# A change to a kernel

A Trainium2 kernel in raw Bass. Each change is traced through the code before it is run; then its result is given, and at the end why.

## The inputs

From the reference program:

~~~python
kernel_name = 'mk_flamingo_gated_d1_seqx_r8_75d11d'
~~~

The reference program's inputs, by name, type and shape:

~~~text
x: float32 [4, 512, 128]
ctx_1024: float32 [4, 77, 128]
mask_BxS2_bk0: bool [4, 77]
g_xattn: float32 [1]
g_ffn: float32 [1]
L0_xattn_W_Q: float32 [128, 128]
L0_xattn_b_Q: float32 [128]
L0_xattn_W_K: float32 [128, 128]
L0_xattn_b_K: float32 [128]
L0_xattn_W_V: float32 [128, 128]
L0_xattn_b_V: float32 [128]
L0_xattn_W_O: float32 [128, 128]
L0_xattn_b_O: float32 [128]
L0_ffn_Wr: float32 [128, 8]
L0_ffn_Wg: float32 [8, 128, 64]
L0_ffn_Wu: float32 [8, 128, 64]
L0_ffn_Wd: float32 [8, 64, 128]
L0_ffn_Sg: float32 [128, 128]
L0_ffn_Su: float32 [128, 128]
L0_ffn_Sd: float32 [128, 128]
L0_ffn_expert_bias: float32 [8]
~~~

## The kernel

This version passes the check below. Parts that the changes do not touch are left out, as marked.

~~~python
from contextlib import ExitStack
import concourse.bass as bass
from concourse import mybir
F32 = mybir.dt.float32
F32R = mybir.dt.float32r
U8 = mybir.dt.uint8
ALU = mybir.AluOpType
ACT = mybir.ActivationFunctionType
AX = mybir.AxisListType
P = 128
B = 4
S = 512
D = 128
NT = S // P
H = 16
DH = D // H
LK = 77
G = 4
HG = H // G
GR = HG * DH
TERMS = 3
KR = TERMS * GR
# ... lines 23 to 25 left out
NC = 5
CH = 2 * NC
GS = 436
E = 8
FE = 64
EC = E * FE // P
FC = EC + 1
EPS = 1e-5
QB = 3
# ... lines 35 to 42 stand in the diff
    return min(P, HALF - P * c)
def kx_parts(half, c):
    parts = []
    if P * c < GK:
        parts.append((2 * half, 2 * half * GS + P * c))
# ... lines 48 to 53 stand in the diff
    def maxima(b, steps=range(3 * NT)):
# ... lines 55 to 69 stand in the diff
          w_r, w_g, w_u, w_d, s_g, s_u, s_d, e_bias, out):
    with ExitStack() as stack:
        def sb(name, shape, dt=F32):
# ... lines 73 to 75 left out
        def sem(name):
            return stack.enter_context(nc.semaphore(name))
        X = sb("X", [P, B, NT, D])
        XR = sb("XR", [P, B, NT, D])
        CTX = sb("CTX", [LK, B, D])
# ... lines 81 to 86 left out
        WGU = sb("WGU", [D, 2, FC * P])
        WD = sb("WD", [P, FC, D])
        ID = sb("ID", [P, P])
        NEG_HALF = sb("NEG_HALF", [P, NT]); EULER = sb("EULER", [P, NT])
        RANK = sb("RANK", [P, E])
        WKX = sb("WKX", [D, G, TERMS, GR])
# ... lines 93 to 101 left out
        SELE = sb("SELE", [2 * E, E, FE], F32R)
        WGUH = sb("WGUH", [D, 2, FC * P], F32R); WGUL = sb("WGUL", [D, 2, FC * P], F32R)
        WRX = sb("WRX", [D, 2, E], F32R)
        WDG = sb("WDG", [P, FC, D])
# ... lines 106 to 108 left out
        AI = sb("AI", [LK, B, 2, LK])
        CT = sb("CT", [D, B, 2, LK])
        ST1 = sb("ST1", [P, B, NT, 6]); MV1 = sb("MV1", [P, B, NT, 2])
        VE1 = sb("VE1", [P, B, NT]); RS1 = sb("RS1", [P, B, NT])
        XN = sb("XN", [P, 2, NT, D]); XNT = sb("XNT", [D, 2, S])
        QH = sb("QH", [D, 2, S], F32R); QL = sb("QL", [D, 2, S], F32R)
        QX = sb("QX", [KR + MR, QB, G, S], F32R)
        KF = sb("KF", [KR, 2, G, LK]); KS = sb("KS", [KR, 2, G, LK], F32R)
        KX = sb("KX", [KR + MR, QB, G * GS], F32R)
        VF = sb("VF", [LK, 2, 2, D // 2])
        VRH = sb("VRH", [LK, 2, 4, D // 2], F32R); VRL = sb("VRL", [LK, 2, 2, D // 2], F32R)
        VBD = sb("VBD", [P, QB, NC, 2, P])
        MX = sb("MX", [P, B, NT, H])
        MHL = sb("MHL", [P, B, NT, G, 2, HG], F32R)
        MT = sb("MT", [2 * H, 2, S], F32R)
        PROB = sb("PROB", [P, PR, S])
# ... lines 125 to 127 left out
        VE2 = sb("VE2", [P, B, NT]); RS2 = sb("RS2", [P, B, NT])
# ... lines 129 to 135 left out
        DM = sb("DM", [P, B, NT]); EX = sb("EX", [P, B, NT]); SM = sb("SM", [P, B, NT])
        W1 = sb("W1", [P, B, NT]); W2 = sb("W2", [P, B, NT])
        RA = sb("RA", [P, B, NT, E]); RB = sb("RB", [P, B, NT, E]); RW = sb("RW", [P, B, NT, E])
        RHL = sb("RHL", [P, B, NT, 2, E], F32R)
        RWT = sb("RWT", [2 * E, B, S], F32R)
        AR = sb("AR", [P, 2, S])
        SL, HID, OUT = XNT, PROB, XN
        dring = [ps("dring0"), ps("dring1")]
        sring = [ps("sring0"), ps("sring1")]
# ... lines 145 to 150 stand in the diff
        d_bk = sem("d_bk")
        d_q = [sem(f"d_q{b}") for b in range(B)]
        d_m = [sem(f"d_m{b}") for b in range(B)]
        d_out = [sem(f"d_out{b}") for b in range(B)]
        pool_step = sem("pool_step")
        const_ready = sem("const_ready")
        xb_ready = sem("xb_ready"); rs1_ready = sem("rs1_ready"); rs2_ready = sem("rs2_ready")
        ex_ready = sem("ex_ready"); wffn_ready = sem("wffn_ready")
        dve = sem("dve")
        prep = sem("prep")
        var1_ready = sem("var1_ready"); xn_ready = sem("xn_ready"); ql_ready = sem("ql_ready")
        ct_ready = sem("ct_ready"); ks_ready = sem("ks_ready"); vr_ready = sem("vr_ready")
        vbd_ready = sem("vbd_ready"); mhl_ready = sem("mhl_ready");
        bias_ready = sem("bias_ready")
        drained = sem("drained")
        at_ready = sem("at_ready"); x1_ready = sem("x1_ready"); var2_ready = sem("var2_ready")
        xn2_ready = sem("xn2_ready"); x2l_ready = sem("x2l_ready"); lg_ready = sem("lg_ready")
        dm_ready = sem("dm_ready"); rhl_ready = sem("rhl_ready")
        ar_ready = sem("ar_ready"); out_ready = sem("out_ready")
        wqx_ready = sem("wqx_ready"); q0h_ready = sem("q0h_ready"); q0l_ready = sem("q0l_ready")
        ct_done = sem("ct_done"); q0_done = sem("q0_done")
# ... lines 172 to 182 stand in the diff
        Q0_BANK = [sring[0], sring[1], acc[0], acc[1]]
        block = stack.enter_context(nc.Block())
        def tok(ap, b):
# ... lines 186 to 191 left out
        def _(sp):
# ... lines 193 to 201 left out
            def send_q(b):
# ... lines 203 to 206 left out
                for g in range(G):
                    rows = slice(GR * g, GR * g + GR)
                    for term, src in enumerate((QH, QH, QL)):
                        sp.dma_start(QX[GR * term:GR * term + GR, b % QB, g, :].bitcast(F32),
                                     src[rows, b % 2, :].bitcast(F32)).then_inc(d_q[b], 16)
            def send_max(b):
                if b >= QB:
                    sp.wait_ge(s_done, CH * (b - QB + 1))
                sp.wait_ge(drained, DRAIN[("mt", b)] + 1)
# ... lines 216 to 222 stand in the diff
            sp.dma_start(WGU[:, 1, EC * P:], s_u).then_inc(d_ffn, 16)
# ... lines 224 to 234 stand in the diff
            for b in range(B):
                sp.wait_ge(d_out[b], 16)
        @block.gpsimd
        def _(pool):
            steps = [0]
            def step(ins):
                steps[0] += 1
                ins.then_inc(pool_step, 1)
                pool.wait_ge(pool_step, steps[0])
# ... lines 244 to 250 left out
            def rstd(mv, ve, rs, b, ready):
                step(pool.tensor_scalar(ve[:, b], mv[:, b, :, 1], EPS, None, ALU.add))
                pool.tensor_tensor(rs[:, b], ve[:, b], NEG_HALF[:], ALU.pow).then_inc(ready, 1)
# ... lines 254 to 270 left out
            for e in range(E):
                last = pool.memset(RANK[:, e:e + 1], float(E - e))
                if e < E - 1:
                    step(last)
            last.then_inc(const_ready, 1)
            def residual_bias(b):
# ... lines 277 to 302 stand in the diff
            act.dma_start(WK[:], w_k).then_inc(d_wk, 16)
            for term in range(TERMS):
                act.dma_start(BQX[GR * term:GR * term + GR, :], b_qx).then_inc(d_bq, 16)
            nc.scalar.preload_act_table_set("natural_log_exp_and_others")
            def repeated(wx, w):
                return act.activation(wx, w[:].rearrange("p (g r) -> p g r", g=G).unsqueeze(2).to_broadcast([D, G, TERMS, GR]), ACT.Copy)
# ... lines 309 to 312 left out
            def xnt(b):
                act.wait_ge(t1_done, b + 1)
                if b == 2:
                    act.wait_ge(q0_done, G)
                if b == 3:
                    act.wait_ge(q_done, 1)
                act.activation(XNT[:, b % 2], pre[:], ACT.Copy).then_inc(xnt_ready, 1)
            def qh(b):
                act.wait_ge(q_done, b)
                if b >= 3:
                    act.wait_ge(d_q[b - 2], 16 * TERMS * G)
                act.activation(QH[:, b % 2], pre[:], ACT.Identity, bias=BQ[:]).then_inc(qh_ready, 1)
            def first_context(pair):
                act.wait_ge(ct_done, pair + 1)
                act.activation(CT[:, 2 * pair:2 * pair + 2].rearrange("p b a k -> p (b a k)"), post[:, 0:4 * LK], ACT.Copy).then_inc(ct_ready, 1)
            def first_queries(g):
                act.wait_ge(q0_done, g + 1)
                act.activation(QX[0:KR, 0, g], Q0_BANK[g][0:KR, :], ACT.Identity, bias=BQX[:, g:g + 1]).then_inc(q0h_ready, 1)
            def indicator(s):
                act.activation(KX[KR:KR + MR, s].rearrange("p (g c) -> p g c", g=G)[:, :, 0:GK]
# ... lines 333 to 348 stand in the diff
                act.activation(PROB[0:rows, n % PR], sring[n % 2][0:rows, :], ACT.Exp, scale=DH ** -0.5).then_inc(exp_ready, 1)
            def inverse(b, half):
                n = 2 * b + half
                num, den = (slice(0, 64), slice(64, P)) if half == 0 else (slice(64, P), slice(0, 64))
                act.wait_ge(pv_done, NC * (n + 1))
                act.activation(LD[num], acc[n % 2][den, :], ACT.Ln).then_inc(ln_ready, 1)
                act.wait_ge(ln_ready, n + 1)
                if n >= 2:
                    act.wait_ge(at_ready, n - 1)
                act.activation(RD[num], LD[num], ACT.Exp, scale=-1.0).then_inc(rd_ready, 1)
# ... lines 359 to 367 stand in the diff
            first_queries(0)
            first_queries(1)
            kx(0)
# ... lines 371 to 373 left out
            xnt(1)
            act.wait_ge(d_bq1, 16)
            qh(1)
            act.wait_ge(prep, PREP_MIH)
            act.activation(IND.rearrange("p (h k) -> p h k", h=H), MIH[:].unsqueeze(2).to_broadcast([2 * H, H, LK]), ACT.Copy).then_inc(ind_ready, 1)
            indicator(1)
            act.wait_ge(d_gate, 32)
            act.activation(TG[:], GATES[:], ACT.Tanh).then_inc(tanh_ready, 1)
            nc.scalar.preload_act_table_set("natural_log_exp_and_others")
# ... lines 383 to 414 stand in the diff
            def step(ins):
                steps[0] += 1
                ins.then_inc(dve, 1)
                v.wait_ge(dve, steps[0])
            def mark(ins):
                steps[0] += 1
                ins.then_inc(dve, 1)
                return steps[0]
            def stats(src, st, mv, b, ready):
# ... lines 424 to 426 left out
                for t in range(NT):
                    last = v.bn_aggr(mv[:, b, t], st[:, b, t])
# ... lines 429 to 431 left out
            def ln1_stats(b):
                v.wait_ge(d_x[b], 16)
                stats(X, ST1, MV1, b, var1_ready)
            def ln1_apply(b):
                v.wait_ge(rs1_ready, b + 1)
                if b >= 2:
                    v.wait_ge(t1_done, b - 1)
                for t in range(NT):
                    v.tensor_scalar(XN[:, b % 2, t], X[:, b, t], MV1[:, b, t, 0:1], RS1[:, b, t:t + 1],
                                    ALU.subtract, ALU.mult).then_inc(xn_ready, 1)
            def ql(b):
                v.wait_ge(q_done, b)
                v.wait_ge(qh_ready, b)
                if b >= 3:
                    v.wait_ge(d_q[b - 2], 16 * TERMS * G)
                v.scalar_tensor_tensor(QL[:, b % 2], pre[:], BQ[:], QH[:, b % 2].bitcast(F32), ALU.add, ALU.subtract).then_inc(ql_ready, 1)
# ... lines 448 to 452 left out
            def full(use):
                v.wait_ge(filled, DRAIN[use] + 1)
                return dring[DRAIN[use] % 2]
# ... lines 456 to 465 left out
            def keys_v(b):
                bank = full(("v", b))
                v.tensor_scalar(VF[:, b % 2], bank[0:LK, 0:D].rearrange("p (a c) -> p a c", a=2), VE[:, b:b + 1], None, ALU.mult).then_inc(drained, 1)
                v.wait_ge(drained, DRAIN[("v", b)] + 1)
                if b >= 2:
                    v.wait_ge(filled, DRAIN[("vr", b - 2, 2)] + 1)
                mark(v.tensor_copy(VRH[:, b % 2, 0:4:3], VF[:, b % 2]))
                step(v.tensor_copy(VRH[:, b % 2, 1:3], VE[:, b:b + 1].unsqueeze(2).to_broadcast([LK, 2, D // 2])))
                v.tensor_tensor(VRL[:, b % 2], VF[:, b % 2], VRH[:, b % 2, 0:4:3].bitcast(F32), ALU.subtract).then_inc(vr_ready, 1)
            def keys_vr(b, i):
                bank = full(("vr", b, i))
                first, last = 2 * i, min(2 * i + 2, NC)
                if i == 0 and b >= QB:
                    v.wait_ge(pv_done, CH * (b - QB + 1))
                v.tensor_tensor(VBD[:, b % QB, first:last].rearrange("p c a (t n) -> p c (a t) n", t=2),
                                bank[:, 0:(last - first) * 2 * P].rearrange("p (c q n) -> p c q n", q=4, n=P // 2),
                                BD[:, first:last].rearrange("p c h d -> p c (h d)").unsqueeze(2).to_broadcast([P, last - first, 4, P // 2]),
                                ALU.mult).then_inc(drained, 1)
            def maximum(b, n):
                bank = full(("mx", b, n))
                h0, h1 = MAXJ[n % 3]
                v.tensor_reduce(MX[:, b, n // 3, h0:h1], bank[:, 0:(h1 - h0) * LK].rearrange("p (h k) -> p h k", k=LK), AX.X, ALU.max).then_inc(drained, 1)
            def split_max(b):
                v.wait_ge(drained, DRAIN[("mx", b, 3 * NT - 1)] + 1)
                mx = MX[:, b].rearrange("p t (g r) -> p (t g) r", g=G)
                hl = MHL[:, b].rearrange("p t g m r -> p (t g) m r")
                step(v.tensor_scalar(hl[:, :, 0, :], mx, -1.0, None, ALU.mult))
                v.scalar_tensor_tensor(hl[:, :, 1, :], mx, -1.0, hl[:, :, 0, :].bitcast(F32), ALU.mult, ALU.subtract).then_inc(mhl_ready, 1)
            def max_rows(b):
                bank = full(("mt", b))
                if b == 2:
                    v.wait_ge(s_done, CH)
                if b == 3:
                    v.wait_ge(d_m[1], 16 * G)
# ... lines 500 to 507 stand in the diff
            def residual(b):
                v.wait_ge(o_done, b + 1)
                v.wait_ge(xb_ready, b + 1)
                v.tensor_tensor(XR[:, b].rearrange("p t d -> p (t d)"), post[:], XR[:, b].rearrange("p t d -> p (t d)"), ALU.add).then_inc(x1_ready, 1)
                v.wait_ge(x1_ready, b + 1)
                stats(XR, ST2, MV2, b, var2_ready)
            def ln2_apply(b):
                v.wait_ge(rs2_ready, b + 1)
                if b >= 1:
                    v.wait_ge(t2_done, b)
                for t in range(NT):
                    v.tensor_scalar(XN2[:, t], XR[:, b, t], MV2[:, b, t, 0:1], RS2[:, b, t:t + 1],
                                    ALU.subtract, ALU.mult).then_inc(xn2_ready, 1)
            def x2l(b):
                v.wait_ge(x2h_ready, b + 1)
                v.tensor_tensor(X2L[:, b], post[:], X2H[:, b].bitcast(F32), ALU.subtract).then_inc(x2l_ready, 1)
# ... lines 524 to 527 left out
            def pick(b, k, logits):
# ... lines 529 to 533 left out
            def route_pick(b):
# ... lines 535 to 544 left out
            def route_weights(b):
                v.wait_ge(ex_ready, b + 1)
                step(v.tensor_scalar(SM[:, b], EX[:, b], 1.0, None, ALU.add))
                step(v.reciprocal(W1[:, b], SM[:, b]))
                step(v.tensor_tensor(W2[:, b], EX[:, b], W1[:, b], ALU.mult))
                mark(v.tensor_tensor(RA[:, b], OH[:, b, 0], over_experts(W1[:, b]), ALU.mult))
                step(v.tensor_tensor(RB[:, b], OH[:, b, 1], over_experts(W2[:, b]), ALU.mult))
                step(v.tensor_tensor(RW[:, b], RA[:, b], RB[:, b], ALU.add))
                step(v.tensor_copy(RHL[:, b, :, 0], RW[:, b]))
                v.tensor_tensor(RHL[:, b, :, 1], RW[:, b], RHL[:, b, :, 0].bitcast(F32), ALU.subtract).then_inc(rhl_ready, 1)
            def finish_rows(b):
# ... lines 556 to 562 stand in the diff
            v.tensor_reduce(MI[KR:KR + MR], ID[KR:KR + MR, KR:KR + MR].rearrange("p (j h) -> p h j", h=HG), AX.X, ALU.add).then_inc(prep, 1)
            v.tensor_reduce(MIH[:].rearrange("p (g h) -> p g h", g=G), ID[0:2 * H, 0:2 * H].rearrange("p (g j h) -> p g h j", g=G, j=2), AX.X, ALU.add).then_inc(prep, 1)
            v.tensor_reduce(SELE0[:], ID[0:2 * E, 0:2 * E].rearrange("p (j e) -> p e j", j=2), AX.X, ALU.add).then_inc(prep, 1)
            v.tensor_copy(SEL[:], ID[0:LK, 0:LK].unsqueeze(1).to_broadcast([LK, 3, LK])).then_inc(prep, 1)
            v.wait_ge(prep, PREP_SELE0)
            v.tensor_copy(SELE[:], SELE0[:].unsqueeze(2).to_broadcast([2 * E, E, FE])).then_inc(prep, 1)
            ln1_stats(0)
# ... lines 570 to 610 left out
            keys_v(1)
            for i in range(3):
                keys_vr(1, i)
            v.wait_ge(tanh_ready, 1)
            v.wait_ge(d_att, 64)
            v.tensor_scalar(WOG[:], WO[:], TG[:, 0:1], None, ALU.mult).then_inc(prep, 1)
            v.tensor_copy(BVB[:], BV[:].to_broadcast([D, P])).then_inc(prep, 1)
            ln1_stats(2)
# ... lines 619 to 688 stand in the diff
            def drained_bank(use):
                n = DRAIN[use]
                if n >= 2:
                    pe.wait_ge(drained, n - 1)
                return dring[n % 2]
            def t1(b):
# ... lines 695 to 700 left out
                for t in range(NT):
                    last = pe.transpose(pre[:, P * t:P * t + P], XN[:, b % 2, t], ID[:])
                last.then_inc(t1_done, 1)
            def q(b):
                pe.wait_ge(xnt_ready, b + 1)
                pe.matmul(pre[:], WQ[:], XNT[:, b % 2], start=True, stop=True).then_inc(q_done, 1)
            def context(pair):
                if pair > 0:
                    pe.wait_ge(ct_ready, pair)
                for b in (2 * pair, 2 * pair + 1):
                    at = 2 * LK * (b - 2 * pair)
                    last = pe.matmul(post[:, at:at + 2 * LK], CTX[:, b], AI[:, b].rearrange("p a k -> p (a k)"), start=True, stop=True)
# ... lines 713 to 715 left out
            def keys_k(b):
                bank = drained_bank(("k", b))
                pe.wait_ge(ct_ready, b // 2 + 1)
                for g in range(G):
                    last = pe.matmul(bank[0:KR, LK * g:LK * g + LK], WKX[:, g].rearrange("p a r -> p (a r)"), CT[:, b, 0],
                                     start=True, stop=True)
                last.then_inc(filled, 1)
            def keys_v(b):
                bank = drained_bank(("v", b))
                pe.matmul(bank[0:LK, 0:D], CT[:, b, 1], WV[:], start=True, stop=True).then_inc(filled, 1)
            def keys_vr(b, i):
                bank = drained_bank(("vr", b, i))
                pe.wait_ge(vr_ready, b + 1)
                sel = SEL[:].rearrange("p a k -> p (a k)")
                for c in range(2 * i, min(2 * i + 2, NC)):
# ... lines 731 to 733 left out
                    last = pe.matmul(both.rearrange("p (q n) -> p q n", q=4)[:, 0:4:3], sel[:, at:at + P], VRL[:, b % 2],
                                     start=False, stop=True)
                last.then_inc(filled, 1)
            def maximum(b, n):
                bank = drained_bank(("mx", b, n))
# ... lines 739 to 741 left out
                while h < h1:
                    g, end = h // HG, min(h1, (h // HG + 1) * HG)
                    at = GS * g + LK * (h - HG * g)
                    last = pe.matmul(bank[:, LK * (h - h0):LK * (end - h0)], QX[0:KR, b % QB, g, P * t:P * t + P],
                                     KX[0:KR, b % QB, at:at + LK * (end - h)], start=True, stop=True)
                    h = end
                last.then_inc(filled, 1)
            def max_rows(b):
                bank = drained_bank(("mt", b))
                pe.wait_ge(mhl_ready, b + 1)
# ... lines 752 to 759 stand in the diff
                    pe.wait_ge(exp_ready, n - 1)
                parts = kx_parts(half, c)
                depth = KR if b == 0 else KR + MR
                for k, (g, at) in enumerate(parts):
                    last = pe.matmul(sring[n % 2][0:rows, :], KX[0:depth, b % QB, at:at + rows], QX[0:depth, b % QB, g],
                                     start=(k == 0), stop=(b > 0 and k == len(parts) - 1))
                if b == 0:
# ... lines 767 to 774 stand in the diff
                    pe.wait_ge(at_ready, 2 * b + half - 1)
                pe.wait_ge(exp_ready, n + 1)
                last = pe.matmul(acc[(2 * b + half) % 2][:], VBD[0:rows, b % QB, c, half], PROB[0:rows, n % PR],
                                 start=(c == 0), stop=(c == NC - 1))
# ... lines 779 to 786 stand in the diff
            def t2(b):
                pe.wait_ge(xn2_ready, NT * (b + 1))
                for t in range(NT):
                    last = pe.transpose(post[:, P * t:P * t + P], XN2[:, t], ID[:])
                last.then_inc(t2_done, 1)
            def logits(b):
                pe.wait_ge(x2l_ready, b + 1)
                if b == 0:
                    pe.wait_ge(wffn_ready, 3)
                for t in range(NT):
                    toks = slice(P * t, P * t + P)
                    at = 2 * E * t
                    pe.matmul(post[:, at:at + 2 * E], X2H[:, b, toks], WRX[:].rearrange("d m e -> d (m e)"), start=True, stop=False)
                    last = pe.matmul(post[:, at:at + E], X2L[:, b, toks], WRX[:, 0], start=False, stop=True)
# ... lines 801 to 810 stand in the diff
                    last = pe.matmul(bank[:], wt[:, w, at], xt[:, b], start=(k == 0), stop=(k == 2))
                last.then_inc(done, 1)
            def gate_up(n):
                b, c = n // FC, CHUNK_ORDER[n % FC]
                if n < 2:
                    pe.wait_ge(exp_ready, CH * B - 1 + n)
                else:
                    pe.wait_ge(silu_ready, n - 1)
                split_product(sring[n % 2], 0, c, b, gate_done)
# ... lines 820 to 842 stand in the diff
                    last = pe.matmul(bank[:, D * t:D * t + D], HID[:, n % HR, P * t:P * t + P], WDG[:, c],
                                     start=(k == 0 and t == 0), stop=(k == FC - 1 and t == NT - 1), skip_group_check=True)
                last.then_inc(y_done if k == FC - 1 else y_chunk, 1)
            pe.wait_ge(const_ready, CONST_ID)
            t1(0)
# ... lines 848 to 872 left out
            keys_k(1)
            max_rows(0)
            keys_v(1)
            for i in range(3):
                keys_vr(1, i)
            pe.wait_ge(prep, PREP_BVB)
            pe.wait_ge(ct_ready, 2)
            pe.matmul(post[:, 0:D], BVB[:], WOG[:], start=True, stop=True).then_inc(bo_done, 1)
# ... lines 881 to 936 stand in the diff
    from concourse.bass_utils import run_bass_kernel_spmd
    names = ["x", "ctx_1024", "mask_BxS2_bk0", "g_xattn", "g_ffn",
# ... lines 939 to 943 left out
    for name in names:
# ... lines 945 to 952 left out
        for i, a in enumerate(views):
            arrays[f"in{i}_{name}"] = a
            args.append(nc.dram_tensor(f"in{i}_{name}", a.shape, mybir.dt.from_np(a.dtype), kind="ExternalInput").ap())
# ... lines 956 to 958 left out
~~~

## The check

Each version is built for the chip and then run in the instruction-level simulator with its race detector on. The run must end, and the outputs must be finite and agree with the reference within bounds. A version can fail by a data race, a semaphore race, a deadlock, NaN or inf, wrong values, a read of memory that it has not written, or a refusal by the build. The simulator fills memory that was never written with NaN and refuses most reads of bytes that still belong to an earlier tile.

## Change 1, to the kernel above

~~~diff
--- before.py
+++ after.py
@@ -35,8 +35,9 @@
 PR = 4
 HR = 4
 LAG = 2
-LAST_ROUTE = 10
-MAX_STEPS = [2, 2, 2, 2, 1, 1, 2]
+CHUNKS = CH * B
+FFN = FC * B
+MAX_RUN = [2, 2, 2, 2, 2, 1, 1]
 EARLY_MAX = 4
 MAXJ = [(0, 6), (6, 12), (12, 16)]
 def chunk_rows(c):
@@ -48,6 +49,28 @@
     if P * c + chunk_rows(c) > GK:
         parts.append((2 * half + 1, 2 * half * GS + P + P * c))
     return parts
+def beside(offset, first=0, **special):
+    steps = [CH * b + offset if b >= first else None for b in range(B)]
+    if "last" in special:
+        steps[-1] = CHUNKS + special["last"]
+    return steps
+STEP = {
+    "ln1_stats": beside(-23, first=3), "ln1_apply": beside(-21, first=3),
+    "t1": beside(-20, first=2), "q": beside(-19, first=2), "qh": beside(-19, first=2), "ql": beside(-18, first=2),
+    "k": beside(-17, first=2), "kx": beside(-16, first=2), "v": beside(-15, first=2), "vr": beside(-14, first=2),
+    "mx": beside(-10, first=1), "split_max": beside(-4, first=1), "mt": beside(-3, first=1),
+    "inverse0": beside(7), "normalise0": beside(8), "inverse1": beside(12), "normalise1": beside(13, last=2),
+    "project": beside(14, last=2), "residual": beside(15, last=3), "ln2": beside(17, last=4), "t2": beside(18, last=5),
+    "x2h": beside(18, last=5), "x2l": beside(19, last=5), "logits": beside(20, last=7), "pick": beside(21, last=7),
+    "weights": beside(24, last=10), "rt": beside(26, last=13),
+}
+def due(stage, step):
+    return [b for b in range(B) if STEP[stage][b] == step]
+def max_due(step):
+    return [(b, n) for b in range(B) if STEP["mx"][b] is not None and 0 <= step - STEP["mx"][b] < len(MAX_RUN)
+            for n in range(sum(MAX_RUN[:step - STEP["mx"][b]]), sum(MAX_RUN[:step - STEP["mx"][b] + 1]))]
+def repeats_due(step):
+    return [(b, i) for b in range(B) for i in range(3) if STEP["vr"][b] is not None and STEP["vr"][b] + i == step]
 def drain_order():
     def repeats(b):
         return [("vr", b, i) for i in range(3)]
@@ -55,15 +78,15 @@
         return [("mx", b, n) for n in steps]
     order = ([("k", 0), ("v", 0)] + maxima(0, range(EARLY_MAX)) + repeats(0) + maxima(0, range(EARLY_MAX, 3 * NT))
              + [("k", 1), ("mt", 0), ("v", 1)] + repeats(1))
-    for b in range(B):
-        if b + 1 < B:
-            order += maxima(b + 1) + [("mt", b + 1)]
-        if b + 2 < B:
-            order += [("k", b + 2), ("v", b + 2)] + repeats(b + 2)
-    ups = [("up", n) for n in range(FC * B)]
-    return order + ups[:LAST_ROUTE] + [("rt",)] + ups[LAST_ROUTE:]
-def max_steps(i):
-    return range(sum(MAX_STEPS[:i]), sum(MAX_STEPS[:i + 1]))
+    for step in range(CHUNKS + FFN):
+        if step >= CHUNKS:
+            order.append(("up", step - CHUNKS))
+        order += [("mx", b, n) for b, n in max_due(step)]
+        for stage in ("mt", "k", "v"):
+            order += [(stage, b) for b in due(stage, step)]
+        order += [("vr", b, i) for b, i in repeats_due(step)]
+        order += [("rt", b) for b in due("rt", step)]
+    return order
 DRAIN = {use: n for n, use in enumerate(drain_order())}
 CHUNK_ORDER = [FC - 1] + list(range(EC))
 def build(nc, x, ctx, mask, mask_t, g_att, g_ffn, w_q, b_q, b_qx, w_k, b_k, w_v, b_v, w_o, b_o,
@@ -145,6 +168,7 @@
         acc = [ps("acc0"), ps("acc1")]
         pre = ps("pre")
         post = ps("post")
+        rw_bank, y_bank = acc[0], [pre, acc[1]]
         d_x = [sem(f"d_x{b}") for b in range(B)]
         d_mask = sem("d_mask"); d_ctx = sem("d_ctx"); d_att = sem("d_att"); d_ffn = sem("d_ffn")
         d_wq = sem("d_wq"); d_wk = sem("d_wk"); d_wv = sem("d_wv"); d_gate = sem("d_gate"); d_bq = sem("d_bq"); d_bq1 = sem("d_bq1")
@@ -172,11 +196,11 @@
         tanh_ready = sem("tanh_ready"); ind_ready = sem("ind_ready")
         xnt_ready = sem("xnt_ready"); qh_ready = sem("qh_ready"); kx_ready = sem("kx_ready")
         exp_ready = sem("exp_ready"); ln_ready = sem("ln_ready"); rd_ready = sem("rd_ready")
-        x2h_ready = sem("x2h_ready"); rwt_ready = sem("rwt_ready"); silu_ready = sem("silu_ready")
+        x2h_ready = sem("x2h_ready"); silu_ready = sem("silu_ready")
         filled = sem("filled")
         t1_done = sem("t1_done"); q_done = sem("q_done"); bo_done = sem("bo_done")
         s_done = sem("s_done"); pv_done = sem("pv_done");
-        o_done = sem("o_done"); t2_done = sem("t2_done"); lg_done = sem("lg_done"); rt_done = sem("rt_done")
+        o_done = sem("o_done"); t2_done = sem("t2_done"); lg_done = sem("lg_done");
         gate_done = sem("gate_done"); rw_done = sem("rw_done"); y_chunk = sem("y_chunk"); y_done = sem("y_done")
         PREP_MK, PREP_MI, PREP_MIH, PREP_SELE0, PREP_SEL, PREP_SELE, PREP_AI, PREP_WO, PREP_BVB = range(1, 10)
         CONST_ID, CONST_PAD, CONST_BD, CONST_RANK = 1, 2, 4, 5
@@ -216,7 +240,6 @@
                 for g in range(G):
                     sp.dma_start(QX[KR:KR + MR, b % QB, g, :].bitcast(F32),
                                  MT[MR * g:MR * g + MR, b % 2, :].bitcast(F32)).then_inc(d_m[b], 16)
-            send_q(1)
             sp.dma_start(WGU[:, 0, 0:EC * P].rearrange("d (e f) -> d e f", e=E), w_g.rearrange("e d f -> d e f")).then_inc(d_ffn, 16)
             sp.dma_start(WGU[:, 1, 0:EC * P].rearrange("d (e f) -> d e f", e=E), w_u.rearrange("e d f -> d e f")).then_inc(d_ffn, 16)
             sp.dma_start(WGU[:, 0, EC * P:], s_g).then_inc(d_ffn, 16)
@@ -224,11 +247,12 @@
             sp.dma_start(WD[:, 0:EC, :], w_d.rearrange("(c e) f d -> (e f) c d", c=EC)).then_inc(d_ffn, 16)
             sp.dma_start(WD[:, EC, :], s_d).then_inc(d_ffn, 16)
             sp.dma_start(WR[:], w_r).then_inc(d_ffn, 16)
-            for b in range(B):
-                if b + 2 < B:
-                    send_q(b + 2)
-                if b + 1 < B:
-                    send_max(b + 1)
+            send_q(1)
+            for now in range(CHUNKS):
+                for b in due("q", now):
+                    send_q(b)
+                for b in due("mt", now):
+                    send_max(b)
             for b in range(B):
                 sp.wait_ge(out_ready, b + 1)
                 sp.dma_start(tok(out, b), OUT[:, b % 2]).then_inc(d_out[b], 16)
@@ -277,26 +301,29 @@
                 pool.wait_ge(d_x[b], 16)
                 pool.wait_ge(bias_ready, 1)
                 pool.tensor_tensor(XR[:, b], X[:, b], BIAS[:].unsqueeze(1).to_broadcast([P, NT, D]), ALU.add).then_inc(xb_ready, 1)
-            pool.wait_ge(var1_ready, 3)
-            rstd(MV1, VE1, RS1, 2, rs1_ready)
-            residual_bias(0)
             pool.wait_ge(d_ffn, 16 * 7)
             pool.tensor_copy(WGUH[:], WGU[:]).then_inc(wffn_ready, 1)
             pool.tensor_copy(WRX[:, 0], WR[:]).then_inc(wffn_ready, 1)
             pool.wait_ge(wffn_ready, 2)
             pool.tensor_tensor(WRX[:, 1], WR[:], WRX[:, 0].bitcast(F32), ALU.subtract).then_inc(wffn_ready, 1)
+            pool.tensor_tensor(WGUL[:], WGU[:], WGUH[:].bitcast(F32), ALU.subtract).then_inc(wffn_ready, 1)
+            pool.wait_ge(var1_ready, 3)
+            rstd(MV1, VE1, RS1, 2, rs1_ready)
+            pool.wait_ge(tanh_ready, 1)
+            pool.tensor_scalar(WDG[:], WD[:], TG[:, 1:2], None, ALU.mult).then_inc(wffn_ready, 1)
+            residual_bias(0)
             pool.wait_ge(var1_ready, 4)
             rstd(MV1, VE1, RS1, 3, rs1_ready)
-            pool.tensor_tensor(WGUL[:], WGU[:], WGUH[:].bitcast(F32), ALU.subtract).then_inc(wffn_ready, 1)
-            pool.wait_ge(tanh_ready, 1)
-            pool.tensor_scalar(WDG[:], WD[:], TG[:, 1:2], None, ALU.mult).then_inc(wffn_ready, 1)
-            for b in range(B):
-                if b + 1 < B:
-                    residual_bias(b + 1)
-                pool.wait_ge(var2_ready, b + 1)
-                rstd(MV2, VE2, RS2, b, rs2_ready)
-                pool.wait_ge(dm_ready, b + 1)
-                pool.tensor_tensor(EX[:, b], EULER[:], DM[:, b], ALU.pow).then_inc(ex_ready, 1)
+            for now in range(CHUNKS + FFN):
+                for b in due("project", now):
+                    if b + 1 < B:
+                        residual_bias(b + 1)
+                for b in due("residual", now):
+                    pool.wait_ge(var2_ready, b + 1)
+                    rstd(MV2, VE2, RS2, b, rs2_ready)
+                for b in due("pick", now):
+                    pool.wait_ge(dm_ready, b + 1)
+                    pool.tensor_tensor(EX[:, b], EULER[:], DM[:, b], ALU.pow).then_inc(ex_ready, 1)
         @block.scalar
         def _(act):
             act.dma_start(WQ[:], w_q).then_inc(d_wq, 16)
@@ -333,16 +360,15 @@
                                .rearrange("p g (h k) -> p g h k", h=HG),
                                MI[KR:KR + MR, :].unsqueeze(1).unsqueeze(3).to_broadcast([MR, G, HG, LK]),
                                ACT.Copy).then_inc(ind_ready, 1)
-            def kx(b):
+            def kx(b, heads=range(HG)):
                 act.wait_ge(ks_ready, b + 1)
                 if b >= QB:
                     act.wait_ge(s_done, CH * (b - QB + 1))
-                for h in range(HG):
+                for h in heads:
                     act.activation(KX[0:KR, b % QB].rearrange("p (g c) -> p g c", g=G)[:, :, LK * h:LK * h + LK],
                                    KS[:, b % 2].bitcast(F32), ACT.Copy, scale=MK[:, h:h + 1]).then_inc(kx_ready, 1)
-            def exp(b, i):
-                n = CH * b + i
-                rows = chunk_rows(i % NC)
+            def exp(n):
+                rows = chunk_rows(n % NC)
                 act.wait_ge(s_done, n + 1)
                 if n >= PR:
                     act.wait_ge(pv_done, n - PR + 1)
@@ -359,9 +385,6 @@
             def x2h(b):
                 act.wait_ge(t2_done, b + 1)
                 act.activation(X2H[:, b], post[:], ACT.Copy).then_inc(x2h_ready, 1)
-            def rwt(b):
-                act.wait_ge(rt_done, b + 1)
-                act.activation(RWT[:, b], post[0:2 * E, :], ACT.Copy).then_inc(rwt_ready, 1)
             xnt(0)
             first_context(0)
             act.wait_ge(d_bq, 48)
@@ -383,32 +406,29 @@
             kx(1)
             indicator(2)
             indicator(0)
-            for b in range(B):
-                for i in range(CH + LAG):
-                    if i < CH:
-                        exp(b, i)
-                    if i == 0 and b >= 1:
-                        inverse(b - 1, 1)
-                    if i == 0 and b + 2 < B:
-                        xnt(b + 2)
-                    if i == 1 and b + 2 < B:
-                        qh(b + 2)
-                    if i == NC + LAG:
-                        inverse(b, 0)
-                    if i == 7 and b >= 1:
-                        x2h(b - 1)
-                    if i == 9 and b + 2 < B:
-                        kx(b + 2)
-                    if i == 11 and b >= 1:
-                        rwt(b - 1)
-            inverse(B - 1, 1)
-            for n in range(FC * B):
+            def silu(n):
                 act.wait_ge(gate_done, n + 1)
                 if n >= 2:
                     act.wait_ge(drained, DRAIN[("up", n - 2)] + 1)
                 act.activation(SL[:, n % 2], sring[n % 2][:], ACT.Silu).then_inc(silu_ready, 1)
-                if n == 3:
-                    x2h(B - 1)
+            for now in range(CHUNKS + FFN):
+                if now < CHUNKS:
+                    exp(now)
+                else:
+                    silu(now - CHUNKS)
+                for half in range(2):
+                    for b in due(f"inverse{half}", now):
+                        if 2 * b + half < 2 * B - 1:
+                            inverse(b, half)
+                for b in due("t1", now):
+                    xnt(b)
+                for b in due("qh", now):
+                    qh(b)
+                for b in range(2, B):
+                    if 0 <= now - STEP["kx"][b] < HG:
+                        kx(b, [now - STEP["kx"][b]])
+                for b in due("x2h", now):
+                    x2h(b)
         @block.vector
         def _(v):
             steps = [0]
@@ -500,8 +520,13 @@
                 v.tensor_copy(MT[:, b % 2], bank[0:2 * H, :]).then_inc(drained, 1)
             def normalise(b, half):
                 n = 2 * b + half
-                num = slice(0, 64) if half == 0 else slice(64, P)
-                v.wait_ge(rd_ready, n + 1)
+                num, den = (slice(0, 64), slice(64, P)) if half == 0 else (slice(64, P), slice(0, 64))
+                if n < 2 * B - 1:
+                    v.wait_ge(rd_ready, n + 1)
+                else:
+                    v.wait_ge(pv_done, NC * (n + 1))
+                    v.wait_ge(at_ready, n - 1)
+                    step(v.reciprocal(RD[num], acc[n % 2][den, :]))
                 if b >= 1:
                     v.wait_ge(o_done, b)
                 v.tensor_tensor(AT[num], acc[n % 2][num, :], RD[num], ALU.mult).then_inc(at_ready, 1)
@@ -556,7 +581,7 @@
                 v.wait_ge(y_done, b + 1)
                 if b >= 2:
                     v.wait_ge(d_out[b - 2], 16)
-                bank = (pre, post)[b % 2]
+                bank = y_bank[b % 2]
                 v.tensor_tensor(OUT[:, b % 2].rearrange("p t d -> p (t d)"), bank[:], XR[:, b].rearrange("p t d -> p (t d)"), ALU.add).then_inc(out_ready, 1)
             v.wait_ge(const_ready, CONST_ID)
             v.tensor_reduce(MK[:], ID[0:KR, 0:KR].rearrange("p (j h d) -> p h j d", j=TERMS, h=HG), AX.XY, ALU.add).then_inc(prep, 1)
@@ -619,70 +644,61 @@
             ln1_apply(2)
             v.wait_ge(bo_done, 1)
             v.scalar_tensor_tensor(BIAS[:], BO[:], TG[:, 0:1], post[:, 0:D], ALU.mult, ALU.add).then_inc(bias_ready, 1)
-            for b in range(B):
-                for i in range(CH + LAG):
-                    if b + 1 < B:
-                        for n in max_steps(i):
-                            maximum(b + 1, n)
-                    if i == 1 and b >= 1:
-                        normalise(b - 1, 1)
-                    if i == 2 and b + 2 < B:
-                        ql(b + 2)
-                    if i == 4 and b >= 1:
-                        residual(b - 1)
-                    if i == 6 and b + 1 < B:
-                        split_max(b + 1)
-                    if i == 5 and b >= 1:
-                        ln2_apply(b - 1)
-                    if i == 7 and b >= 1:
-                        x2l(b - 1)
-                    if i == 8 and b + 1 < B:
-                        max_rows(b + 1)
-                    if i == 8 and b + 2 < B:
-                        keys_k(b + 2)
-                    if i == 7 and b + 3 < B:
-                        ln1_stats(b + 3)
-                    if i == 8:
-                        normalise(b, 0)
-                    if i == 8 and b + 2 < B:
-                        keys_v(b + 2)
-                    if i == 9 and b + 3 < B:
-                        ln1_apply(b + 3)
-                    if i == 9 and b >= 1:
-                        route_pick(b - 1)
-                    if i >= 9 and b + 2 < B:
-                        keys_vr(b + 2, i - 9)
-                    if i == 10 and b >= 1:
-                        route_weights(b - 1)
-            normalise(B - 1, 1)
-            for n in range(FC * B):
-                c = CHUNK_ORDER[n % FC]
-                b = n // FC
+            def hidden(n):
+                c, b = CHUNK_ORDER[n % FC], n // FC
                 bank = full(("up", n))
-                if n >= HR:
-                    v.wait_ge(y_chunk, n - HR + 1)
+                if n < HR:
+                    v.wait_ge(pv_done, CHUNKS - HR + n + 1)
+                elif (n - HR) % FC < FC - 1:
+                    v.wait_ge(y_chunk, (n - HR) - (n - HR) // FC + 1)
+                else:
+                    v.wait_ge(y_done, (n - HR) // FC + 1)
                 v.wait_ge(silu_ready, n + 1)
                 if c == FC - 1:
                     v.tensor_tensor(HID[:, n % HR], SL[:, n % 2], bank[:], ALU.mult).then_inc(drained, 1)
                 else:
                     v.wait_ge(rw_done, EC * b + c + 1)
-                    v.tensor_tensor(AR[:, n % 2], SL[:, n % 2], acc[c % 2][:], ALU.mult).then_inc(ar_ready, 1)
+                    v.tensor_tensor(AR[:, n % 2], SL[:, n % 2], rw_bank[:], ALU.mult).then_inc(ar_ready, 1)
                     v.wait_ge(ar_ready, EC * b + c + 1)
                     v.tensor_tensor(HID[:, n % HR], AR[:, n % 2], bank[:], ALU.mult).then_inc(drained, 1)
-                if n == 1:
-                    residual(B - 1)
-                if n == 2:
-                    ln2_apply(B - 1)
-                if n == 3:
-                    x2l(B - 1)
-                if n == 4:
-                    route_pick(B - 1)
-                if n == 6:
-                    route_weights(B - 1)
-                if n == LAST_ROUTE - 1:
-                    v.tensor_copy(RWT[:, B - 1], full(("rt",))[0:2 * E, :]).then_inc(drained, 1)
-                if n % FC == 2 and n > FC:
-                    finish_rows(n // FC - 1)
+            for now in range(CHUNKS + FFN):
+                if now >= CHUNKS:
+                    hidden(now - CHUNKS)
+                for half in range(2):
+                    for b in due(f"normalise{half}", now):
+                        normalise(b, half)
+                for b, n in max_due(now):
+                    maximum(b, n)
+                for b in due("split_max", now):
+                    split_max(b)
+                for b in due("ql", now):
+                    ql(b)
+                for b in due("mt", now):
+                    max_rows(b)
+                for b in due("k", now):
+                    keys_k(b)
+                for b in due("v", now):
+                    keys_v(b)
+                for b, i in repeats_due(now):
+                    keys_vr(b, i)
+                for b in due("residual", now):
+                    residual(b)
+                for b in due("ln2", now):
+                    ln2_apply(b)
+                for b in due("x2l", now):
+                    x2l(b)
+                for b in due("ln1_stats", now):
+                    ln1_stats(b)
+                for b in due("ln1_apply", now):
+                    ln1_apply(b)
+                for b in due("pick", now):
+                    route_pick(b)
+                for b in due("weights", now):
+                    route_weights(b)
+                for b in due("rt", now):
+                    v.tensor_copy(RWT[:, b], full(("rt", b))[0:2 * E, :]).then_inc(drained, 1)
+                if now > CHUNKS + FC and (now - CHUNKS) % FC == LAG:
+                    finish_rows((now - CHUNKS) // FC - 1)
             finish_rows(B - 1)
         @block.tensor
         def _(pe):
@@ -752,8 +768,8 @@
                 for t in range(NT):
                     last = pe.transpose(bank[0:2 * H, P * t:P * t + P], MHL[:, b, t].rearrange("p g m r -> p (g m r)").bitcast(F32), ID[:])
                 last.then_inc(filled, 1)
-            def scores(b, i):
-                n = CH * b + i
+            def scores(n):
+                b, i = n // CH, n % CH
                 half, c = i // NC, i % NC
                 rows = chunk_rows(c)
                 if n >= 2:
@@ -767,8 +783,8 @@
                     at = half * HALF + P * c
                     last = pe.matmul(sring[n % 2][0:rows, :], IND[:, at:at + rows], MT[:, 0], start=False, stop=True)
                 last.then_inc(s_done, 1)
-            def weigh(b, i):
-                n = CH * b + i
+            def weigh(n):
+                b, i = n // CH, n % CH
                 half, c = i // NC, i % NC
                 rows = chunk_rows(c)
                 if c == 0 and 2 * b + half >= 2:
@@ -779,8 +795,7 @@
                 last.then_inc(pv_done, 1)
             def project(b):
                 pe.wait_ge(at_ready, 2 * b + 2)
-                if b >= 1:
-                    pe.wait_ge(rwt_ready, b)
+                pe.wait_ge(*((lg_ready, b) if b >= 1 else (bias_ready, 1)))
                 for t in range(NT):
                     last = pe.matmul(post[:, D * t:D * t + D], AT[:, P * t:P * t + P], WOG[:], start=True, stop=True)
                 last.then_inc(o_done, 1)
@@ -801,10 +816,10 @@
                 last.then_inc(lg_done, 1)
             def routing_rows(b):
                 pe.wait_ge(rhl_ready, b + 1)
-                bank = post if b < B - 1 else drained_bank(("rt",))
+                bank = drained_bank(("rt", b))
                 for t in range(NT):
                     last = pe.transpose(bank[0:2 * E, P * t:P * t + P], RHL[:, b, t].rearrange("p m e -> p (m e)").bitcast(F32), ID[:])
-                last.then_inc(rt_done if b < B - 1 else filled, 1)
+                last.then_inc(filled, 1)
             def split_product(bank, w, c, b, done):
                 at = slice(P * c, P * c + P)
                 for k, (wt, xt) in enumerate(((WGUH, X2H), (WGUH, X2L), (WGUL, X2H))):
@@ -820,23 +835,21 @@
                 split_product(drained_bank(("up", n)), 1, c, b, filled)
                 if c < EC:
                     m = EC * b + c
-                    pe.wait_ge(at_ready, 2 * B)
-                    if m >= 2:
-                        pe.wait_ge(ar_ready, m - 1)
-                    if b < B - 1:
-                        pe.wait_ge(rwt_ready, b + 1)
+                    if m >= 1:
+                        pe.wait_ge(ar_ready, m)
                     else:
-                        pe.wait_ge(drained, DRAIN[("rt",)] + 1)
-                    pe.matmul(acc[c % 2][:], SELE[:, 2 * c:2 * c + 2].rearrange("p e f -> p (e f)"), RWT[:, b], start=True, stop=True).then_inc(rw_done, 1)
+                        pe.wait_ge(at_ready, 2 * B - 1)
+                    pe.wait_ge(drained, DRAIN[("rt", b)] + 1)
+                    pe.matmul(rw_bank[:], SELE[:, 2 * c:2 * c + 2].rearrange("p e f -> p (e f)"), RWT[:, b], start=True, stop=True).then_inc(rw_done, 1)
             def down(n):
                 b, k = n // FC, n % FC
                 c = CHUNK_ORDER[k]
-                bank = (pre, post)[b % 2]
+                bank = y_bank[b % 2]
                 pe.wait_ge(drained, DRAIN[("up", n)] + 1)
                 if k == 0 and b == 0:
                     pe.wait_ge(wffn_ready, 5)
                 if k == 0 and b == 1:
-                    pe.wait_ge(lg_ready, B)
+                    pe.wait_ge(at_ready, 2 * B)
                 if k == 0 and b >= 2:
                     pe.wait_ge(out_ready, b - 1)
                 for t in range(NT):
@@ -881,56 +894,44 @@
             pe.wait_ge(drained, DRAIN[("mt", 0)] + 1)
             pe.wait_ge(ind_ready, QB + 1)
             pe.wait_ge(const_ready, CONST_PAD)
-            for b in range(B):
-                if b > 0:
-                    pe.wait_ge(d_m[b], 16 * G)
-                for i in range(CH + LAG):
-                    if i < CH:
-                        scores(b, i)
-                    if b + 1 < B:
-                        if i == 0:
-                            pe.wait_ge(kx_ready, HG * (b + 2))
-                            pe.wait_ge(d_q[b + 1], 16 * TERMS * G)
-                        for n in max_steps(i):
-                            maximum(b + 1, n)
-                    if i == 0 and b + 2 < B:
-                        t1(b + 2)
-                    if i == 1 and b + 2 < B:
-                        q(b + 2)
-                    if i == 3 and b >= 1:
-                        if b == 1:
-                            pe.wait_ge(bias_ready, 1)
-                        project(b - 1)
-                    if i == 6 and b >= 1:
-                        t2(b - 1)
-                    if i == 8 and b + 1 < B:
-                        max_rows(b + 1)
-                    if i == 8 and b + 2 < B:
-                        keys_k(b + 2)
-                    if i == 8 and b + 2 < B:
-                        keys_v(b + 2)
-                    if i == 8 and b >= 1:
-                        logits(b - 1)
-                    if i >= 9 and b + 2 < B:
-                        keys_vr(b + 2, i - 9)
-                    if i == 11 and b >= 1:
-                        routing_rows(b - 1)
-                    if i >= LAG:
-                        weigh(b, i - LAG)
-            pe.wait_ge(wffn_ready, 4)
-            for n in range(FC * B + LAG):
-                if n < FC * B:
-                    gate_up(n)
-                if n == 0:
-                    project(B - 1)
-                if n == 3:
-                    t2(B - 1)
-                if n == 4:
-                    logits(B - 1)
-                if n == LAST_ROUTE - 1:
-                    routing_rows(B - 1)
-                if n >= LAG:
-                    down(n - LAG)
+            for now in range(CHUNKS + FFN + LAG):
+                if now < CHUNKS:
+                    if now % CH == 0 and now > 0:
+                        pe.wait_ge(d_m[now // CH], 16 * G)
+                    scores(now)
+                elif now < CHUNKS + FFN:
+                    if now == CHUNKS:
+                        pe.wait_ge(wffn_ready, 4)
+                    gate_up(now - CHUNKS)
+                for b, n in max_due(now):
+                    if n == 0:
+                        pe.wait_ge(kx_ready, HG * (b + 1))
+                        pe.wait_ge(d_q[b], 16 * TERMS * G)
+                    maximum(b, n)
+                for b in due("t1", now):
+                    t1(b)
+                for b in due("q", now):
+                    q(b)
+                for b in due("project", now):
+                    project(b)
+                for b in due("t2", now):
+                    t2(b)
+                for b in due("mt", now):
+                    max_rows(b)
+                for b in due("k", now):
+                    keys_k(b)
+                for b in due("v", now):
+                    keys_v(b)
+                for b in due("logits", now):
+                    logits(b)
+                for b, i in repeats_due(now):
+                    keys_vr(b, i)
+                for b in due("rt", now):
+                    routing_rows(b)
+                if LAG <= now < CHUNKS + LAG:
+                    weigh(now - LAG)
+                elif now >= CHUNKS + LAG:
+                    down(now - CHUNKS - LAG)
 def kernel(**inputs):
     import numpy as np
     import concourse.bacc as bacc
~~~

### Trace

1. The hunks, in order.
 - Constants: CHUNKS = 40, FFN = 20, `MAX_RUN`, and the STEP table with `due`, `max_due` and `repeats_due`.
 - `drain_order` is rebuilt per step; `("rt", b)` now exists for every b.
 - Banks: `rw_bank` = acc[0], `y_bank` = [pre, acc[1]]. Semaphores rwt_ready and rt_done go.
 - SP: send_q(1) moves behind the FFN loads, and the later sends follow steps.
 - Pool: the weight splits come before rstd 2, and the loop follows steps.
 - ACT: kx goes head by head, rwt is removed, silu joins the loop.
 - DVE: normalise(3,1) uses `reciprocal`; finish_rows uses the new banks; one loop with `hidden`.
 - PE: one loop; project, routing_rows, gate_up and down get other waits.

2. STEP by hand.
 - t1: 0, 10 for b = 2, 3. q and qh: 1, 11. ql: 2, 12. k: 3, 13. kx: 4 to 7 and 14 to 17. v: 5, 15. vr: 6 to 8 and 16 to 18.
 - mx starts at 0, 10, 20 for b = 1..3. MAX_RUN sums to 12 over seven steps, so it ends at 6, 16, 26. split_max: 6, 16, 26. mt: 7, 17, 27.
 - For b = 3: normalise0 38, normalise1 42, project 42, residual 43, ln2 44, t2 45, x2l 45, logits and pick 47, weights 50, rt 53.
 - split_max follows maximum in the DVE body, so it has all 12.

3. Does the drain numbering match both engines? The list goes up, mx, mt, k, v, vr, rt. PE issues gate_up, maximum, max_rows, keys_k, keys_v, keys_vr, routing_rows. DVE issues hidden, maximum, max_rows, keys_k, keys_v, keys_vr, the RWT copy. Shared steps: 6 (mx 1, vr 2/0), 16 (mx 2, vr 3/0), 26 (mx 3, rt 0), 46 (up 6, rt 2), 53 (up 13, rt 3). All agree, so ring parity and counts hold.

4. Is VBD complete before weigh, which prints no wait on it? vr(1,2) precedes mx(1,0). The `drained` waits of the later mx(1) uses cover it before weigh(10) at step 12. vr(3,2) at 18 is covered by mx(3) at 20 to 26, before weigh(30) at 32. The slot rewrite for b = 3 waits `pv_done` 10, met at PE step 11. Closed.

5. KX and QX slots. kx(3) waits s_done 10 before slot 0. kx_ready gets four increments per b, so mx(2,0) waits 12 and mx(3,0) waits 16, matching `HG * (b + 1)`. d_q[b] is waited there too, ahead of scores(10b). d_m[b] is waited at 10, 20, 30, with send_max at 7, 17, 27. SP's FFN loads ahead of send_q(1) have no printed wait, so they only delay. The waits inside send_q and t1 are left out; the send order (q2, max1, q3, max2, max3) matches production.

6. Pool order. Can it starve DVE's preamble? DVE's `ln1_apply(2)` needs rs1_ready 3, now behind d_ffn 112 and tanh_ready. ACT's tanh precedes its loop and depends on qh(1), the MIH prep and d_gate, none of which needs rstd 2. residual_bias(0) waits bias_ready, which follows ln1_apply(2), whose rstd is already issued. rstd 3 waits ln1_stats(3) at DVE 7 and serves ln1_apply(3) at 9. In the loop: bias 1 at 14, rstd at 15, EX at 21, bias 2 at 24, rstd at 25; each producer is at the same DVE step or earlier. No cycle. The wffn_ready counts stay at WRX 3, WGUL 4, WDG 5.

7. Bank `post` without rwt_ready. project(b) waits lg_ready b. pick(0..2) at 21, 31, 41 precede project(1..3) at 24, 34, 42. residual's read precedes ln2 and therefore t2; x2l waits x2h before logits. Routing rows no longer use post. project(0) waits bias_ready for the BIAS read. The lg_ready increment is left out, but the old down already relied on it to free post.

8. acc[0] as rw_bank. Its last attention user is half 6, read by ACT's Ln and by normalise(3,0), which makes at_ready 7. Gate_up(1), m = 0, waits `2 * B - 1` = 7. For m = 1, `ar_ready` 1 means that the single bank has been read; m = 15 waits 15. hidden waits rw_done m + 1. No overwrite. RWT[b] waits its rt drain: b = 3 is copied at DVE 53 and first used by gate_up(16) at 56.

9. acc[1] and pre as y banks. down(5) waits at_ready 8, after normalise(3,1) has read acc[1]. down(0) writes pre. Its last readers are qh(3) and ql(3) at 11 and 12, ordered through ql's qh_ready wait and DVE's later drained count. down(10) and down(15) wait out_ready 1 and 2, from finish_rows at 47 and 52. finish_rows(0) needs y_done 1, from down(4) at PE 46.

10. normalise(3,1): n = 7, num 64..127, den 0..63. `pv_done` 40 is weigh(39) at PE 41. RD[64:128] was last written by ACT for n = 5 and read by normalise(2,1); DVE has waited rd_ready through 7. `step` fences the reciprocal before the multiply reads RD. VectorE may read fp32 PSUM. Output quadrant 2 against input quadrant 0 is no two-SBUF-input case: the Trainium skill, in "VectorE: DVE Perf Modes", tracks input and output start quadrants separately and only holds the instruction. inverse(3,1) is skipped on ACT, so rd_ready is never awaited at 8. The multiply has one PSUM input.

11. HID over PROB. hidden(0) waits pv_done 37, so weigh(36), reader of slot 0, is done; hidden(3) waits 40. hidden(4) waits y_chunk 1, down(0). hidden(8) waits y_done 1, down(4). hidden(9) waits y_chunk 5, and down(5) is the fifth non-final chunk. hidden(19): j = 15 gives 15 - 3 + 1 = 13, and down(15) is the thirteenth. Correct.

12. Cycle at the seam. PE 41: gate_up(1), then weigh(39). PE 42: gate_up(2) needs ar_ready 1 from hidden(1), whose pv_done 38 came at PE 39. project(3) needs at_ready 8, from DVE 42 after hidden(2), which needs pv_done 39, silu 3 and rw_done 2, all out by gate_up(2). down(0) follows and frees hidden(4). ACT 45 waits t2_done 4, whose XN2 comes from DVE 44 through pool's rstd. hidden(4) needs rw_done 4 from PE 44. gate_up(5) at PE 45 has no RW product. It drains.

13. sring at the seam: gate_up(0) waits exp_ready 39 and gate_up(1) waits 40, each covering the last reader of its bank. SL over XNT: silu follows gate_done, which PE issues after q(3). Finish steps 47, 52, 57 and the tail give four rows.

14. Forecast: no fault found. The riskiest new access is the RW product into acc[0] while attention's last halves finish, closed by `pe.wait_ge(at_ready, 2 * B - 1)` and then by `pe.wait_ge(ar_ready, m)`. The remaining doubt is in the left-out waits of send_q, t1 and keys_k.

Verdict before the run: it passes the check (chance of passing: 83 in 100).

### Result

The version passed the check.

## Why change 1 passed

A near version deadlocked:

~~~text
DeadlockException: Deadlock detected!
simulate(): machine quiescent with 5 timeline(s) still parked — deadlock:
  Core 0: PE waits for DVE, DVE waits for PE.
  Core 0: PE is stuck at I-2153 (EventSemaphore, just before kernel.py:841): ar_ready (Sem154) is 12 and must be >= 13. DVE I-1260 (TensorTensor, kernel.py:659) would add 1, but comes 1 instruction after I-1259, where DVE is stuck; 3 more instructions would add to it.
  Core 0: DVE is stuck at I-1259 (EventSemaphore, just before kernel.py:659): y_chunk (Sem182) is 12 and must be >= 13. PE I-2160 (Matmult, kernel.py:854) would add 1, but comes 6 instructions after I-2153, where PE is stuck; 3 more instructions would add to it.
[cut]
~~~

From that version to this one:

~~~diff
--- before.py
+++ after.py
@@ -650,6 +650,8 @@
                 if n < HR:
                     v.wait_ge(pv_done, CHUNKS - HR + n + 1)
+                elif (n - HR) % FC < FC - 1:
+                    v.wait_ge(y_chunk, (n - HR) - (n - HR) // FC + 1)
                 else:
-                    v.wait_ge(y_chunk, n - HR + 1)
+                    v.wait_ge(y_done, (n - HR) // FC + 1)
                 v.wait_ge(silu_ready, n + 1)
                 if c == FC - 1:
~~~

The easiest place to break is `hidden` waiting for a free HID slot while PE waits for `hidden`. By the code, `down` increments `y_done` on a batch's fifth chunk and `y_chunk` on the other four. With one `rw_bank`, `pe.wait_ge(ar_ready, m)` makes each product wait for the previous product's reader.

The near version waited `y_chunk, n - HR + 1` throughout. hidden(16) then asks for 13, but down(0..3), down(5..8) and down(10..13) supply only 12; the thirteenth is down(15). PE issues gate_up(17) before down(15), and that product, m = 13, waits `ar_ready` 13, which hidden(16) supplies. The message shows exactly this: `ar_ready` 12 of 13 and `y_chunk` 12 of 13.

Here hidden(16) has j = 12, where j = n - HR. `(n - HR) - (n - HR) // FC + 1` gives 11, which is down(12), the slot's true last reader, issued at PE step 54. hidden(8), hidden(13) and hidden(18) wait `y_done` 1, 2 and 3.

The old wait also stands in the original passing kernel. Two banks, `acc[c % 2]`, with `pe.wait_ge(ar_ready, m - 1)` protected it: gate_up(17) needed only 12, so down(15) could follow.

On a chip. No chip run of this version is shown, and a pass in the simulator leaves that open.

The trace in hindsight. The forecast was right. Step 11 decided it: its counts for hidden(4), (8), (9) and (19) recount correctly against `down`. Progress of `hidden` against `gate_up` was argued only at the seam: step 12's "It drains" stops at gate_up(5) and never runs hidden(16) against gate_up(17), where the near version stuck. Step 14 named the `rw_bank` wait as the riskiest access but for overwriting, not for the cycle that it tightens.

Step 3 is false in "Shared steps: 6 (mx 1, vr 2/0), 16": steps 3, 5, 7, 13, 15 and 17 are shared as well, for example mt 1 with vr 2/1 at 7. The orders agree there too.

Step 6 is false where it puts `rs1_ready` 3 behind `tanh_ready`: Pool issues rstd 2 after the `d_ffn` wait and the weight splits but before `pool.wait_ge(tanh_ready, 1)`, so only WDG and what follows it wait for the tanh. Its conclusion of no cycle stands.

Steps 5 and 7 rested partly on left-out lines of `send_q`, `t1` and the `lg_ready` increment; the pass settles those doubts for the simulator.

To carry over. When a double-buffered PSUM bank becomes single, or a wait mixes groups whose last item increments another semaphore, map each waited count to the instruction that supplies it, and run the late trips for a cycle.
